# A change to a kernel

A Trainium2 kernel in Tile for eight cores. Each change is traced through the code before it is run; then its result is given, and at the end why.

## The inputs

From the reference program:

~~~python
kernel_name = 'mk_vit_tower_d1_tok_img4096_r4_60071d'
~~~

The reference program's inputs, by name, type and shape, before any split over the cores:

~~~text
x: bfloat16 [16, 128, 64, 2]
L0_tok_log_dt: bfloat16 [128]
L0_tok_B: bfloat16 [128, 64, 2]
L0_tok_inv_A_real: bfloat16 [128, 64]
L0_tok_A_imag: bfloat16 [128, 64]
L0_attn_wq: bfloat16 [4096, 1024]
L0_attn_wk: bfloat16 [1024, 1024]
L0_attn_wv: bfloat16 [1024, 1024]
L0_attn_wo: bfloat16 [1024, 4096]
L0_ffn_W: bfloat16 [1024, 1024]
L0_ffn_bias: bfloat16 [1024]
L0_ffn_A: bfloat16 [16, 16, 1024]
L0_ffn_Bf: bfloat16 [16, 1024, 16]
L0_ffn_coeffs: bfloat16 [16]
L0_ffn_scales: bfloat16 [16]
~~~

## The kernel

This version passes the check below.

~~~python
import math
from contextlib import ExitStack
import numpy as np
from concourse import mybir
from concourse.libnrt import CoreAddress
from concourse.replica_groups import get_dma_mask_from_physical, logical_to_physical_core_id
F32 = mybir.dt.float32
BF = mybir.dt.bfloat16
I32 = mybir.dt.int32
ACT = mybir.ActivationFunctionType
ALU = mybir.AluOpType
AX = mybir.AxisListType
ET = mybir.EngineType
R8 = ("core_a", "core_b", "hbm")
GROUPS = [list(range(8))]
MAGIC = 12582912.0
TURN = 4294967296.0
NK = 18
def input_shard_spec():
    return {
        "x": (None, R8, None, None),
        "L0_tok_log_dt": (R8,),
        "L0_tok_B": (R8, None, None),
        "L0_tok_inv_A_real": (R8, None),
        "L0_tok_A_imag": (R8, None),
        "L0_attn_wq": (R8, None),
        "L0_attn_wk": (R8, None),
        "L0_attn_wv": (R8, None),
        "L0_attn_wo": (R8, None),
        "L0_ffn_W": (R8, None),
        "L0_ffn_Bf": (None, R8, None),
    }
def _to_rank0(arm):
    rank = arm.logical % 8
    phys = [logical_to_physical_core_id(arm.logical - rank + r, arm.node_id_4) for r in range(8)]
    masks = [get_dma_mask_from_physical(p, phys[0]) for p in phys]
    return rank, CoreAddress.from_physical(phys[0]), masks
def _consts():
    import ml_dtypes
    p = np.arange(128)
    im = p >= 64
    inv = 1.0 / 10000.0 ** (np.arange(0, 128, 2, dtype=np.float64) / 128)
    ang = np.arange(128)[None, :] * inv[p % 64][:, None]
    f = np.zeros((128, 384), np.float32)
    f[:, 0:128] = np.cos(ang).T
    f[:, 128:256] = (np.sin(ang) * np.where(p < 64, -1.0, 1.0)[:, None]).T
    f[:, 256:384] = np.where(np.arange(128)[None, :] <= p[:, None], 0.0, -1e30)
    b = np.zeros((128, 256), np.float32)
    b[:, 0:128] = np.eye(128)
    b[:, 128:256] = 1.0 / 1024
    def q(t):
        return np.int64(t * TURN).astype(np.uint32).view(np.int32)
    k = np.concatenate([128 * np.arange(8), 128 * np.arange(8), [1, 1]])
    c = np.zeros((128, 128), np.int32)
    c[:, 0:7] = 2 ** np.arange(7)
    c[:, 7:25] = k
    c[:, 25:33] = q(0.25)
    c[:64, 41] = q(0.25)
    c[64:, 42] = q(0.75)
    c[:, 43] = np.where(im, q(0.5), q(0.25))
    g = c.view(np.float32)
    g[:, 44:62] = k
    g[:, 62:69] = 2.0 ** np.arange(7)
    g[:, 70] = np.where(im, 0.0, -1.0)
    g[:, 71] = np.where(im, 1.0, 0.0)
    g[:, 72] = 1e-5
    g[:, 73] = 1.0
    g[:, 74] = -0.5
    return f, b.astype(ml_dtypes.bfloat16), c
def kernel(tc, ins, outs):
    nc = tc.nc
    ctx = ExitStack()
    V, S, G, T = nc.vector, nc.scalar, nc.gpsimd, nc.tensor
    out = outs[0]
    cf_np, cb_np, ci_np = _consts()
    cf_d = nc.inline_tensor(cf_np, name="cst_f")
    cb_d = nc.inline_tensor(cb_np, name="cst_b")
    ci_d = nc.inline_tensor(ci_np, name="cst_i")
    with tc.sbuf_pool(name="const", bufs=1) as cp, tc.sbuf_pool(
        name="work", bufs=2
    ) as wp, tc.sbuf_pool(name="nat", bufs=7) as np_, tc.psum_pool(name="mm", bufs=4) as pmm, tc.psum_pool(
        name="sc", bufs=2
    ) as psc, tc.psum_pool(name="tr", bufs=2) as ptr:
        cf = cp.tile([128, 384], F32, name="cf")
        cb = cp.tile([128, 256], BF, name="cb")
        ci = cp.tile([128, 128], I32, name="ci")
        cif = ci[:].bitcast(F32)
        ident = cb[:, 0:128]
        ones = cb[:, 128:256]
        eps = cif[:, 72:73]
        cmask = cf[:, 256:384]
        wv_all = cp.tile([128, 8, 8, 128], BF, name="wv_all")
        wk_all = cp.tile([128, 8, 8, 128], BF, name="wk_all")
        wq_all = [cp.tile([128, 8, 8, 128], BF, name=f"wq_all{j}") for j in range(4)]
        wo_all = [cp.tile([128, 8, 8, 128], BF, name="wo_all0")]
        xT = cp.tile([128, 8, 2, 8, 16], BF, name="xT")
        shared = [wv_all, wk_all, *wq_all, *wo_all, xT]
        bias_b = cp.tile([128, 1024], BF, name="bias_b")
        early = tc.sbuf_pool(name="early", bufs=1)
        ep = early.__enter__()
        ctx.enter_context(tc.manual_schedule(engines={ET.PE, ET.Activation, ET.DVE, ET.Pool, ET.SP}))
        ld_b = ep.tile([128, 16], BF, name="ld_b")
        prm_b = ep.tile([16, 4, 2, 64], BF, name="prm_b")
        xn = ep.tile([128, 2, 2, 128], BF, name="xn")
        nat = {}
        def load_nat(name, ap, eng=nc.sync):
            t = np_.tile([128, 1024], BF, name="nat")
            eng.dma_start(out=t[:], in_=ap)
            nat[name] = t
        def load_a(i, nm, eng):
            eng.dma_start(out=prm_b[:, i], in_=ins[nm][:, :].unsqueeze(1).to_broadcast([16, 2, 64]))
        nc.sync.dma_start(out=ld_b[:], in_=ins["L0_tok_log_dt"][:].partition_broadcast(128))
        S.dma_start(out=cb[:], in_=cb_d[:, :])
        load_a(0, "L0_tok_inv_A_real", nc.sync)
        load_a(1, "L0_tok_A_imag", S)
        nc.sync.dma_start(out=ci[:], in_=ci_d[:, :])
        S.dma_start(
            out=prm_b[:, 2:4].rearrange("h a b n -> h (a b n)").rearrange("h (a f) -> h a f", a=2),
            in_=ins["L0_tok_B"][:, :, :].rearrange("h n r -> h (n r)").unsqueeze(1).to_broadcast([16, 2, 128]),
        )
        load_nat("wk", ins["L0_attn_wk"][:, :])
        xrow = ins["x"][:, :, :, :].rearrange("c h n r -> (c h) (n r)").rearrange("(t p) f -> p t f", p=128)
        for t in range(2):
            nc.sync.dma_start(out=xn[:, t], in_=xrow[:, t].unsqueeze(1).to_broadcast([128, 2, 128]))
        load_nat("wv", ins["L0_attn_wv"][:, :])
        for j in range(4):
            load_nat(f"wq{j}", ins["L0_attn_wq"][j * 128 : (j + 1) * 128, :])
            if j == 1:
                nc.sync.dma_start(out=cf[:], in_=cf_d[:, :])
        load_nat("wo0", ins["L0_attn_wo"][:, 0:1024])
        snds = {}
        wkp = []
        mrow = ep.tile([128, 128], BF, name="mrow")
        def keep_warm(n):
            p = pmm.tile([128, 512], F32, name="mm")
            for _ in range(n):
                T.matmul(p[:], lhsT=ident, rhs=nat["wk"][:, 0:512], start=True, stop=True)
        def centre_sum(name):
            dst = snds[name] = np_.tile([128, 1024], BF, name="snd")
            nm = snds[name + "m"] = wp.tile([128, 1], F32, name="nmean")
            S.activation(dst[:], nat[name][:], ACT.Copy, scale=-1.0 / 1024, accum_out=nm[:])
        def centre(name, eng=V):
            w = nat[name]
            eng.tensor_scalar(w[:], w[:], snds[name + "m"][:], None, op0=ALU.add)
        def flip(name, pool=ptr):
            p = snds[name + "p"] = pool.tile([128, 1024], BF, name="tr" if pool is ptr else "mm")
            for a in range(8):
                T.transpose(p[:, a * 128 : (a + 1) * 128], nat[name][:, a * 128 : (a + 1) * 128], ident)
        def flip_wk():
            V.tensor_scalar(mrow[:], ones, snds["wkm"][:], 1024.0, op0=ALU.mult, op1=ALU.mult)
            for q in range(2):
                p = pmm.tile([128, 512], F32, name="mm")
                for i in range(4):
                    a = q * 4 + i
                    o = p[:, i * 128 : (i + 1) * 128]
                    T.matmul(o, lhsT=nat["wk"][:, a * 128 : (a + 1) * 128], rhs=ident, start=True, stop=False)
                    T.matmul(o, lhsT=mrow[:], rhs=ident, start=False, stop=True)
                wkp.append(p)
        def evict_wk():
            for q in range(2):
                S.activation(snds["wk"][:, q * 512 : (q + 1) * 512], wkp[q][:], ACT.Copy)
        def evict(name, eng):
            if name not in snds:
                snds[name] = np_.tile([128, 1024], BF, name="snd")
            p = snds.pop(name + "p")
            if eng is V:
                V.tensor_copy(snds[name][:], p[:])
            else:
                S.activation(snds[name][:], p[:], ACT.Copy)
        def ag(cc, k, dst, src):
            inc = cc.remote_dma_broadcast_einops(
                dst[:].rearrange("p r a o -> p r (a o)"), src[:], remote_sem=cc.sems[k], repeat="R p f -> S p R f"
            )
            cc.wait_inc(cc.sems[k], inc, acquire=[dst[:]])
        cm1 = tc.collective(replica_groups=GROUPS, shared_outs=[t[:] for t in shared], sems=8)
        cc1 = cm1.__enter__()
        sem_of = {"wk": 0, "wv": 2, "wq0": 3, "wq1": 4, "wq2": 5, "wq3": 6, "wo0": 7}
        dst_of = {"wk": wk_all, "wv": wv_all, "wo0": wo_all[0]}
        dst_of.update({f"wq{j}": wq_all[j] for j in range(4)})
        def send1(name):
            ag(cc1, sem_of[name], dst_of[name], snds.pop(name))
        sm = ep.tile([128, 24, 16], F32, name="sm")
        def s_(i, n=1):
            return sm[:, i] if n == 1 else sm[:, i : i + n]
        dt = s_(0)
        S.activation(dt, ld_b[:], ACT.Exp)
        pt = psc.tile([128, 512], F32, name="sc")
        pb = pmm.tile([128, 512], F32, name="mm")
        def spread(o, lhsT):
            T.matmul(o, lhsT=lhsT, rhs=ident[0:16, 0:16], start=True, stop=True)
        for k in range(2):
            spread(pt[:, k * 16 : (k + 1) * 16], prm_b[:, k].rearrange("h a n -> h (a n)"))
        bri = prm_b[:, 2:4].rearrange("h a b n -> h (a b n)").rearrange("h (m r) -> h m r", r=2)
        for i, r in enumerate((0, 1, 0)):
            spread(pb[:, i * 16 : (i + 1) * 16], bri[:, :, r])
        ar, prm, t0, t1 = s_(1), s_(2, 4), s_(6), s_(7)
        ai = s_(2)
        Fi = ep.tile([128, 16], I32, name="Fi")
        S.activation(ar, pt[:, 0:16], ACT.Exp)
        V.tensor_copy(ai, pt[:, 16:32])
        centre_sum("wk")
        V.scalar_tensor_tensor(t0, in0=ai, scalar=TURN / (2 * math.pi), in1=dt, op0=ALU.mult, op1=ALU.mult)
        V.tensor_scalar(t1, t0, MAGIC * TURN, MAGIC * TURN, op0=ALU.add, op1=ALU.subtract)
        V.tensor_tensor(Fi[:], t0, t1, op=ALU.subtract)
        dar = s_(8)
        V.scalar_tensor_tensor(dar, in0=ar, scalar=-1.0, in1=dt, op0=ALU.mult, op1=ALU.mult)
        V.tensor_copy(s_(3, 3).rearrange("p a h -> p (a h)"), pb[:, 0:48])
        xri = ep.tile([128, 2, 16, 16, 2], BF, name="xri")
        px = psc.tile([128, 512], F32, name="sc")
        for t in range(2):
            for r in range(2):
                T.matmul(
                    px[:, (r * 2 + t) * 128 : (r * 2 + t + 1) * 128],
                    lhsT=xn[:, t].rearrange("p a f -> p (a f)").rearrange("p (m r) -> p m r", r=2)[:, :, r],
                    rhs=ident,
                    start=True,
                    stop=True,
                )
        FK = ep.tile([128, 7, 16], I32, name="FK")
        pa = ep.tile([128, NK, 16], I32, name="pa")
        G.tensor_tensor(
            FK[:], Fi[:].unsqueeze(1).to_broadcast([128, 7, 16]),
            ci[:, 0:7].unsqueeze(2).to_broadcast([128, 7, 16]), op=ALU.mult,
        )
        NM = NK + 7
        pm = ep.tile([128, NM, 16], F32, name="pm")
        G.tensor_tensor(
            pm[:], dar.unsqueeze(1).to_broadcast([128, NM, 16]),
            cif[:, 44 : 44 + NM].unsqueeze(2).to_broadcast([128, NM, 16]), op=ALU.mult,
        )
        G.tensor_tensor(
            pa[:], Fi[:].unsqueeze(1).to_broadcast([128, NK, 16]),
            ci[:, 7:25].unsqueeze(2).to_broadcast([128, NK, 16]), op=ALU.mult,
        )
        G.tensor_tensor(pa[:], pa[:], ci[:, 25:43].unsqueeze(2).to_broadcast([128, NK, 16]), op=ALU.add)
        sq, hs_, ri, pab = s_(9, 2), s_(11), s_(12), s_(13, 2)
        al, be, al2 = s_(15), s_(16), s_(17)
        side = [
            lambda: V.tensor_tensor(sq, s_(1, 2), s_(1, 2), op=ALU.mult),
            lambda: V.tensor_tensor(hs_, s_(9), s_(10), op=ALU.add),
            lambda: V.tensor_scalar(hs_, hs_, 0.5, None, op0=ALU.mult),
            lambda: V.reciprocal(ri, hs_),
            lambda: V.tensor_tensor(sq, s_(1, 2), ri.unsqueeze(1).to_broadcast([128, 2, 16]), op=ALU.mult),
            lambda: V.tensor_tensor(pab, sq, s_(3, 2), op=ALU.mult),
            lambda: V.tensor_tensor(al, s_(14), s_(13), op=ALU.subtract),
            lambda: V.tensor_tensor(pab, sq, s_(4, 2), op=ALU.mult),
            lambda: V.tensor_tensor(be, s_(13), s_(14), op=ALU.add),
            lambda: V.tensor_copy(al2, al),
        ]
        ph = ep.tile([128, 128, 16], I32, name="ph")
        V.tensor_copy(ph[:, 0], ci[:, 43:44].to_broadcast([128, 16]))
        for f in side[:3]:
            f()
        for e in range(7):
            k = 1 << e
            V.tensor_tensor(
                ph[:, k : 2 * k], ph[:, 0:k], FK[:, e].unsqueeze(1).to_broadcast([128, k, 16]), op=ALU.add
            )
            side[3 + e]()
            if e == 2:
                flip_wk()
        S.activation(pm[:], pm[:], ACT.Exp)
        mf = ep.tile([128, 16, 64], F32, name="mf", tag="dm")
        mb = ep.tile([128, 16, 128], BF, name="mb")
        G.memset(mf[:, :, 0], 1.0)
        def grow(o, e, hs=slice(0, 16)):
            k = 1 << e
            G.tensor_tensor(
                o, mf[:, hs, 0:k],
                pm[:, NK + e, hs].unsqueeze(2).to_broadcast([128, hs.stop - hs.start, k]), op=ALU.mult,
            )
        SC = 2 * math.pi / TURN * (1 - 2.0**-22)
        zs = ep.tile([128, NK, 16], F32, name="zs")
        vb = ep.tile([128, 16, 128], BF, name="vb")
        S.activation(zs[:], pa[:], ACT.Sin, scale=SC)
        evict_wk()
        for r in range(2):
            S.activation(
                xri[:, r].rearrange("p h c t -> p c h t"),
                px[:, r * 256 : (r + 1) * 256]
                .rearrange("p (c h) -> p c h", c=16)
                .unsqueeze(3)
                .to_broadcast([128, 16, 16, 2]),
                ACT.Copy,
            )
        for e in range(6):
            if e == 5:
                send1("wk")
            k = 1 << e
            grow(mf[:, :, k : 2 * k], e)
        for i in range(2):
            grow(mb[:, i * 8 : i * 8 + 8, 64:128], 6, slice(i * 8, i * 8 + 8))
        for k in range(2):
            bs = slice(k * 64, k * 64 + 64)
            S.activation(vb[:, :, bs], ph[:, bs].rearrange("p b h -> p h b"), ACT.Sin, scale=SC)
        S.activation(mb[:, 0:8, 0:64], mf[:, 0:8], ACT.Copy)
        G.tensor_copy(mb[:, 8:16, 0:64], mf[:, 8:16])
        flip("wv", pmm)
        flip("wq0", pmm)
        evict("wv", S)
        evict("wq0", S)
        V.tensor_tensor(zs[:], zs[:], pm[:, 0:NK], op=ALU.mult)
        X = zs[:, 16:18]
        V.tensor_tensor(X, X, cif[:, 70:72].unsqueeze(2).to_broadcast([128, 2, 16]), op=ALU.add)
        xa, xb = s_(9, 2), s_(11, 2)
        V.tensor_tensor(xa, X, s_(15, 2), op=ALU.mult)
        V.tensor_tensor(xb, X, s_(16, 2), op=ALU.mult)
        V.tensor_tensor(s_(20), s_(9), s_(10), op=ALU.add)
        V.tensor_tensor(s_(21), s_(11), s_(12), op=ALU.subtract)
        V.tensor_copy(s_(22), s_(20))
        wa = ep.tile([128, 4, 8, 16], F32, name="wa")
        z2 = zs[:, 0:16].rearrange("p (z a) h -> p z a h", z=2)
        for k in range(2):
            V.tensor_tensor(
                wa[:, 2 * k : 2 * k + 2], s_(20 + k, 2).unsqueeze(2).to_broadcast([128, 2, 8, 16]), z2, op=ALU.mult
            )
        Wb = ep.tile([128, 2, 16, 8], BF, name="Wb")
        V.tensor_tensor(Wb[:, 0].rearrange("p h a -> p a h"), wa[:, 0], wa[:, 1], op=ALU.add)
        V.tensor_tensor(Wb[:, 1].rearrange("p h a -> p a h"), wa[:, 2], wa[:, 3], op=ALU.subtract)
        P = ep.tile([128, 2, 16, 16, 8], BF, name="P")
        def product(r, k, n):
            hs = slice(k * n, k * n + n)
            V.tensor_tensor(
                P[:, r, hs].rearrange("p h c a -> p (h c a)"),
                xri[:, r, hs].rearrange("p h c t -> p (h c) t").unsqueeze(2).to_broadcast([128, n * 16, 4, 2]),
                Wb[:, r, hs].unsqueeze(2).to_broadcast([128, n, 16, 8]),
                op=ALU.mult,
            )
        def decay(hs, eng):
            eng.tensor_tensor(vb[:, hs], vb[:, hs], mb[:, hs], op=ALU.mult)
        xs = ep.tile([128, 16, 8, 16], BF, name="xs", tag="dm")
        def kernel_mm(q):
            pk = pmm.tile([128, 512], F32, name="mm")
            for i in range(4):
                h = q * 4 + i
                for r in range(2):
                    T.matmul(
                        pk[:, i * 128 : (i + 1) * 128],
                        lhsT=vb[:, h, :],
                        rhs=P[:, r, h].rearrange("p c a -> p (c a)"),
                        start=r == 0,
                        stop=r == 1,
                    )
            return pk
        def kernel_out(q, pk, eng, half=None):
            o = xs[:, :, :, q * 4 : q * 4 + 4]
            i_ = pk[:].rearrange("p (h c a) -> p c a h", h=4, a=8)
            if half is not None:
                o, i_ = o[:, 8 * half : 8 * half + 8], i_[:, 8 * half : 8 * half + 8]
            if eng is V:
                V.tensor_copy(o, i_)
            else:
                S.activation(o, i_, ACT.Copy)
        decay(slice(8, 12), G)
        product(0, 0, 8)
        product(1, 0, 8)
        decay(slice(0, 8), V)
        keep_warm(13)
        pk = [kernel_mm(0), kernel_mm(1)]
        for q in (2, 3):
            product(0, q, 4)
            product(1, q, 4)
            if q == 3:
                decay(slice(12, 16), V)
            pk.append(kernel_mm(q))
        for q in range(3):
            kernel_out(q, pk[q], S)
        for k in range(2):
            kernel_out(3, pk[3], V if k else S, k)
        inc = cc1.remote_dma_broadcast_einops(
            xT[:].rearrange("p r c a h -> p r (c a h)"),
            xs[:].rearrange("p (s c) a h -> p s (c a h)", s=8),
            remote_sem=cc1.sems[1],
            rearrange="R p s f -> s p R f",
        )
        cc1.wait_inc(cc1.sems[1], inc, acquire=[xT[:]])
        for j in (1, 2, 3):
            flip(f"wq{j}", ptr if j < 3 else pmm)
        keep_warm(6)
        for j in (1, 2, 3):
            evict(f"wq{j}", V)
        for nm in ("wv", "wq0"):
            send1(nm)
        S.activation(s_(23), s_(0), ACT.Exp)
        early.__exit__(None, None, None)
        late = tc.sbuf_pool(name="late", bufs=1)
        lp = late.__enter__()
        lw = ctx.enter_context(tc.sbuf_pool(name="latew", bufs=2))
        l3 = ctx.enter_context(tc.sbuf_pool(name="late3", bufs=3))
        A_n = lp.tile([128, 2, 1024], BF, name="A_n")
        nc.sync.dma_start(out=A_n[:], in_=ins["L0_ffn_A"][:, :, :].rearrange("(t e) r d -> (e r) t d", t=2))
        load_nat("ww", ins["L0_ffn_W"][:, :])
        nc.sync.dma_start(out=bias_b[:], in_=ins["L0_ffn_bias"][:].partition_broadcast(128))
        Bf_n = lp.tile([128, 16, 16], BF, name="Bf_n")
        nc.sync.dma_start(out=Bf_n[:], in_=ins["L0_ffn_Bf"][:, :, :].rearrange("e o r -> o e r"))
        wer = lp.tile([128, 4], BF, name="wer")
        for t in range(2):
            for i, nm in enumerate(("L0_ffn_coeffs", "L0_ffn_scales")):
                nc.sync.dma_start(
                    out=wer[:, 2 * i + t : 2 * i + t + 1],
                    in_=ins[nm][8 * t : 8 * t + 8].unsqueeze(1).to_broadcast([8, 16]).unsqueeze(2),
                )
        for j in range(1, 4):
            load_nat(f"wo{j}", ins["L0_attn_wo"][:, j * 1024 : (j + 1) * 1024])
        def prep(nm, ev=V):
            flip(nm)
            evict(nm, ev)
        xc = cp.tile([128, 8, 2, 8, 16], BF, name="xc")
        xcf = xc[:].rearrange("p a c r h -> p a (c r h)")
        xsq = lp.tile([128, 2, 8, 128], BF, name="xsq")
        xsum = lp.tile([128, 2, 256], BF, name="xsum")
        Vt = cp.tile([128, 2, 1024], BF, name="Vt")
        x4 = Vt[:, 0, :].rearrange("p (a t) -> p a t", a=4)
        for c in range(2):
            v = [xT[:, :, c, 4 * k : 4 * k + 4, :].rearrange("p r a h -> p a r h") for k in range(2)]
            V.tensor_tensor(
                x4[:, :, c * 128 : (c + 1) * 128].rearrange("p a (r h) -> p a r h", r=8), v[0], v[1], op=ALU.add
            )
        V.tensor_tensor(x4[:, 0:2], x4[:, 0:2], x4[:, 2:4], op=ALU.add)
        V.tensor_tensor(xsum[:, 0], x4[:, 0], x4[:, 1], op=ALU.add)
        cosr = cp.tile([128, 2, 128], F32, name="cosr")
        sinr = cp.tile([128, 2, 128], BF, name="sinr")
        cos2 = cosr[:].rearrange("p c s -> p (c s)").unsqueeze(1).to_broadcast([128, 2, 256])
        sin2 = sinr[:].rearrange("p c s -> p (c s)").unsqueeze(1).to_broadcast([128, 2, 256])
        def two(ap):
            return ap.rearrange("p (k t) -> p k t", k=2)
        def project(w, g0, direct=False, mid=None):
            p = pmm.tile([128, 512], F32, name="mm")
            for i in range(2):
                for a in range(8):
                    T.matmul(
                        p[:, i * 256 : (i + 1) * 256],
                        lhsT=w[:, g0 + i, a, :],
                        rhs=xT[:, :, :, a, :].rearrange("p r c h -> p c r h") if direct else xcf[:, a, :],
                        start=a == 0,
                        stop=a == 7,
                    )
                if mid and i == 0:
                    mid()
            return p
        def rope(dst, p):
            rope2(dst, p, rope1(p))
        def rope1(p):
            qs = lw.tile([128, 512], BF, name="qs")
            S.activation(qs[0:64, :], p[64:128, :], ACT.Copy)
            S.activation(qs[64:128, :], p[0:64, :], ACT.Copy)
            return qs
        def rope2(dst, p, qs):
            m1 = lw.tile([128, 512], BF, name="m1")
            V.tensor_tensor(two(m1[:]), two(p[:]), cos2, op=ALU.mult)
            V.tensor_tensor(two(qs[:]), two(qs[:]), sin2, op=ALU.mult)
            G.tensor_tensor(dst, qs[:], m1[:], op=ALU.add)
        Kt = cp.tile([128, 8, 256], BF, name="Kt")
        def kdst(g):
            return Kt[:, g : g + 2, :].rearrange("p g t -> p (g t)")
        pk = [project(wk_all, 0, True)]
        pst = psc.tile([128, 512], F32, name="sc")
        T.matmul(pst[:, 0:256], lhsT=ones, rhs=xsum[:, 0], start=True, stop=True)
        meanb = lp.tile([128, 2, 128], BF, name="meanb")
        mT = cp.tile([128, 2], F32, name="mT")
        S.activation(meanb[:].rearrange("p c t -> p (c t)"), pst[:, 0:256], ACT.Copy)
        for c in range(2):
            V.tensor_tensor(
                xc[:, :, c],
                xT[:, :, c].rearrange("p r a h -> p a r h"),
                meanb[:, c].unsqueeze(1).to_broadcast([128, 8, 128]),
                op=ALU.subtract,
            )
        xcc = [xcf[:, :, c * 128 : (c + 1) * 128] for c in range(2)]
        S.activation(xsq[:, 0], xcc[0], ACT.Square)
        V.tensor_tensor(xsq[:, 1], xcc[1], xcc[1], op=ALU.mult)
        V.tensor_tensor(xsq[:, :, 0:4], xsq[:, :, 0:4], xsq[:, :, 4:8], op=ALU.add)
        V.tensor_tensor(xsq[:, :, 0:2], xsq[:, :, 0:2], xsq[:, :, 2:4], op=ALU.add)
        V.tensor_tensor(xsum[:, 1].rearrange("p (c t) -> p c t", c=2), xsq[:, :, 0], xsq[:, :, 1], op=ALU.add)
        pk.append(project(wk_all, 2, True))
        pk.append(project(wk_all, 4))
        pvar = psc.tile([128, 512], F32, name="sc")
        for c in range(2):
            T.matmul(pvar[:, 2 + c : 3 + c], lhsT=meanb[:, c, :], rhs=ident[:, 0:1], start=True, stop=True)
            T.matmul(
                pvar[:, c : c + 1], lhsT=xsum[:, 1, c * 128 : (c + 1) * 128], rhs=ones[:, 0:1], start=True, stop=True
            )
        rT = cp.tile([128, 2], F32, name="rT")
        V.tensor_scalar(rT[:], pvar[:, 0:2], 1e-5, None, op0=ALU.add)
        G.tensor_tensor(rT[:], rT[:], cif[:, 74:75].to_broadcast([128, 2]), op=ALU.pow)
        V.tensor_copy(mT[:], pvar[:, 2:4])
        diag = lp.tile([128, 2, 128], F32, name="diag")
        for c in range(2):
            V.tensor_scalar(diag[:, c], ident, rT[:, c : c + 1], None, op0=ALU.mult)
        ptab = psc.tile([128, 512], F32, name="sc")
        def tables():
            for i in range(2):
                for c in range(2):
                    T.matmul(
                        ptab[:, (2 * i + c) * 128 : (2 * i + c + 1) * 128], lhsT=cf[:, i * 128 : (i + 1) * 128],
                        rhs=diag[:, c], start=True, stop=True,
                    )
        pk.append(project(wk_all, 6, mid=tables))
        qk = [rope1(pk[0])]
        V.tensor_copy(cosr[:].rearrange("p c s -> p (c s)"), ptab[:, 0:256])
        S.activation(sinr[:].rearrange("p c s -> p (c s)"), ptab[:, 256:512], ACT.Copy)
        qk.append(rope1(pk[1]))
        rope2(kdst(0), pk[0], qk[0])
        rope2(kdst(2), pk[1], qk[1])
        send1("wq1")
        for i in (2, 3):
            rope(kdst(2 * i), pk[i])
        send1("wq2")
        send1("wq3")
        def lora_centre(t):
            nm = wp.tile([128, 1], F32, name="nmean")
            S.activation(xsq[:, 0].rearrange("p a t -> p (a t)"), A_n[:, t], ACT.Copy, scale=-1.0 / 1024, accum_out=nm[:])
            V.tensor_scalar(A_n[:, t], A_n[:, t], nm[:], None, op0=ALU.add)
        for c in range(2):
            for q in range(2):
                p = pmm.tile([128, 512], F32, name="mm")
                for a in range(8):
                    T.matmul(
                        p[:],
                        lhsT=xcf[:, a, c * 128 : (c + 1) * 128],
                        rhs=wv_all[:, q * 4 : q * 4 + 4, a, :],
                        start=a == 0,
                        stop=a == 7,
                    )
                o = Vt[:, c, q * 512 : (q + 1) * 512]
                if q:
                    V.tensor_scalar(o, p[:], rT[:, c : c + 1], None, op0=ALU.mult)
                else:
                    S.activation(o, p[:], ACT.Copy, scale=rT[:, c : c + 1])
                if c + q == 1:
                    lora_centre(c)
        centre_sum("ww")
        centre("ww")
        attnT = lp.tile([128, 8, 4, 256], BF, name="attnT")
        scl = 1.0 / math.sqrt(128.0)
        units = [(j, g) for j in range(4) for g in (0, 2, 4, 6)]
        N = len(units)
        pq, Qs, PR, SU, PT, PO = {}, {}, {}, {}, {}, {}
        def proj(u):
            j, g = units[u]
            pq[u] = project(wq_all[j], g)
        def rope_a(u):
            pq[u] = pq[u], rope1(pq[u])
        def rope_b(u):
            Qs[u] = l3.tile([128, 512], BF, name="Q")
            rope2(Qs[u][:], *pq.pop(u))
        def ropeq(u):
            Qs[u] = l3.tile([128, 512], BF, name="Q")
            rope(Qs[u][:], pq.pop(u))
        def blk(i, c):
            return slice(i * 256 + c * 128, i * 256 + c * 128 + 128)
        IC = [(i, c) for i in range(2) for c in range(2)]
        def scores(u):
            j, g = units[u]
            ps = psc.tile([128, 512], F32, name="sc")
            Q = Qs.pop(u)
            for i, c in IC:
                T.matmul(
                    ps[:, blk(i, c)],
                    lhsT=Q[:, blk(i, c)],
                    rhs=Kt[:, g + i, c * 128 : (c + 1) * 128],
                    start=True,
                    stop=True,
                )
            return ps
        def softmax(u, ps):
            s = lw.tile([128, 512], F32, name="s")
            mx = l3.tile([128, 4], F32, name="mx")
            pr = l3.tile([128, 512], BF, name="pr")
            su = l3.tile([128, 4], F32, name="su")
            for n, (i, c) in enumerate(IC):
                V.tensor_tensor_reduce(
                    out=s[:, blk(i, c)],
                    in0=ps[:, blk(i, c)],
                    in1=cmask,
                    scale=-scl,
                    scalar=3.0e38,
                    op0=ALU.add,
                    op1=ALU.min,
                    accum_out=mx[:, n : n + 1],
                )
            for n, (i, c) in enumerate(IC):
                S.activation(
                    pr[:, blk(i, c)], s[:, blk(i, c)], ACT.Exp, scale=-1.0, bias=mx[:, n : n + 1],
                    accum_out=su[:, n : n + 1],
                )
            PR[u], SU[u] = pr, su
        def normalise(u):
            su = SU.pop(u)
            V.reciprocal(su[:], su[:])
            b = PR[u][:].rearrange("p (n k) -> p n k", n=4)
            G.tensor_tensor(b, b, su[:].unsqueeze(2).to_broadcast([128, 4, 128]), op=ALU.mult)
        def transpose(u):
            pT = ptr.tile([128, 1024], BF, name="tr")
            pr = PR.pop(u)
            for i, c in IC:
                T.transpose(pT[:, blk(i, c)], pr[:, blk(i, c)], ident)
            PT[u] = lw.tile([128, 512], BF, name="prT")
            V.tensor_copy(PT[u][:], pT[:, 0:512])
        def pv(u):
            j, g = units[u]
            po = psc.tile([128, 512], F32, name="sc")
            pT = PT.pop(u)
            for i, c in IC:
                T.matmul(
                    po[:, blk(i, c)],
                    lhsT=Vt[:, c, (g + i) * 128 : (g + i + 1) * 128],
                    rhs=pT[:, blk(i, c)],
                    start=True,
                    stop=True,
                )
            PO[u] = po
        def out_copy(u):
            j, g = units[u]
            if u % 2:
                V.tensor_copy(attnT[:, g : g + 2, j, :], two(PO.pop(u)[:]))
            else:
                S.activation(attnT[:, g : g + 2, j, :], two(PO.pop(u)[:]), ACT.Copy)
        cc3 = {}
        def open2():
            for j in (1, 2, 3):
                tag = ("wv_all", "wk_all", "wq_all0")[j - 1]
                wo_all.append(cp.tile([128, 8, 8, 128], BF, name=f"wo_all{j}", tag=tag))
            cc3["ww"] = cp.tile([128, 8, 8, 128], BF, name="ww_all", tag="wq_all1")
            cc3["cm"] = tc.collective(
                replica_groups=GROUPS, shared_outs=[*(t[:] for t in wo_all[1:]), cc3["ww"][:]], sems=4
            )
            cc3["cc"] = cc3["cm"].__enter__()
        def wo_piece(j):
            prep(f"wo{j}")
            ag(cc3["cc"], j - 1, wo_all[j], snds.pop(f"wo{j}"))
        BwT = lp.tile([128, 2, 128], BF, name="BwT")
        wern = lp.tile([128, 2], F32, name="wern")
        def lora():
            V.tensor_tensor(wern[:], wer[:, 0:2], wer[:, 2:4], op=ALU.mult)
            p = ptr.tile([128, 1024], BF, name="tr")
            for t in range(2):
                T.transpose(
                    p[:, t * 128 : (t + 1) * 128], Bf_n[:, 8 * t : 8 * t + 8, :].rearrange("o e r -> o (e r)"), ident
                )
            for t in range(2):
                V.tensor_scalar(
                    BwT[:, t, :], p[:, t * 128 : (t + 1) * 128], wern[:, t : t + 1], None, op0=ALU.mult
                )
        def ww_piece(q):
            s_ww = snds["ww"]
            p = ptr.tile([128, 512], F32, name="tr")
            for i in range(4):
                a = q * 4 + i
                o = p[:, i * 128 : (i + 1) * 128]
                T.matmul(o, lhsT=nat["ww"][:, a * 128 : (a + 1) * 128], rhs=ident, start=True, stop=False)
                for t in range(2):
                    T.matmul(o, lhsT=A_n[:, t, a * 128 : (a + 1) * 128], rhs=BwT[:, t, :], start=False, stop=t == 1)
            V.tensor_copy(s_ww[:, q * 512 : (q + 1) * 512], p[:])
            if q:
                ag(cc3["cc"], 3, cc3["ww"], s_ww)
                cc3["cm"].__exit__(None, None, None)
        pw = {}
        CH = [(jj, g) for jj in range(4) for g in range(8)]
        def wo_cols(q):
            return (q * 4, 4) if q < 2 else (q * 2, 2)
        def wo_mm(c, q, n):
            b, k = wo_cols(q)
            if n == 0:
                pw[c, q] = pmm.tile([128, 512], F32, name="mm")
            jj, g = CH[n]
            T.matmul(
                pw[c, q][:, 0 : k * 128],
                lhsT=attnT[:, g, jj, c * 128 : (c + 1) * 128],
                rhs=wo_all[g // 2][:, b : b + k, (g % 2) * 4 + jj, :],
                start=n == 0,
                stop=False,
            )
        def residual(c, q):
            b, k = wo_cols(q)
            for i in range(k):
                T.matmul(
                    pw[c, q][:, i * 128 : (i + 1) * 128],
                    lhsT=xcf[:, b + i, c * 128 : (c + 1) * 128],
                    rhs=ident,
                    start=False,
                    stop=i == k - 1,
                )
        early_wo = [(0, q, n) for q in range(2) for n in range(24)]
        def fill(k):
            for _ in range(min(k, len(early_wo))):
                wo_mm(*early_wo.pop(0))
        proj(0)
        proj(1)
        ropeq(0)
        prep("wo0")
        send1("wo0")
        cm1.__exit__(None, None, None)
        proj(2)
        ropeq(1)
        for u in range(N + 3):
            if u < N:
                ps = scores(u)
            if 0 <= u - 3 < N and u % 2:
                out_copy(u - 3)
            if 0 <= u - 1 < N:
                normalise(u - 1)
            if u + 2 < N:
                rope_a(u + 2)
            if u < N:
                softmax(u, ps)
            if 0 <= u - 2 < N:
                transpose(u - 2)
            if 0 <= u - 3 < N and u % 2 == 0:
                out_copy(u - 3)
            if u + 2 < N:
                rope_b(u + 2)
            if u + 3 < N:
                proj(u + 3)
            else:
                fill(8 if u < N else 12)
            if u == 5:
                open2()
                wo_piece(1)
            elif u == 6:
                wo_piece(2)
            elif u == 7:
                wo_piece(3)
            elif u == 8:
                lora()
            elif u in (9, 10):
                ww_piece(u - 9)
            if 0 <= u - 2 < N:
                pv(u - 2)
        ww_all = cc3["ww"]
        fill(99)
        for q in range(2):
            for n in range(24, 32):
                wo_mm(0, q, n)
            residual(0, q)
        x2Ts = [np_.tile([128, 1024], BF, name="nat") for _ in range(2)]
        oss = [np_.tile([128, 1024], BF, name="nat")]
        x2a = lp.tile([128, 2, 1024], BF, name="x2a", tag="A_n")
        og = [cp.tile([128, 8, 1024], BF, name=f"og{c}", tag=f"wq_all{c + 2}") for c in range(2)]
        st, mv, rs, h2b = {}, {}, {}, {}
        V.memset(og[1][:], 0.0)
        def raw(c, q):
            b, k = wo_cols(q)
            b, k = b * 128, k * 128
            if q == 0:
                st[c] = wp.tile([128, 2 + c, 6], F32, name=f"st{c}")
                h2b[c] = cp.tile([128, 1024], F32, name=f"h2b{c}", tag=("Kt", "Vt")[c])
            S.activation(x2a[:, c, b : b + k], pw[c, q][:, 0:k], ACT.Copy)
            V.bn_stats(st[c][:, q - (q > 1), :], pw[c, q][:, 0:k])
        def bias(c, q):
            b, k = wo_cols(q)
            b = slice(b * 128, (b + k) * 128)
            V.scalar_tensor_tensor(
                h2b[c][:, b], in0=pw[c, q][:, 0 : k * 128], scalar=mT[:, c : c + 1], in1=bias_b[:, b], op0=ALU.add,
                op1=ALU.add,
            )
        def norm2(c):
            mv = wp.tile([128, 2], F32, name="mv")
            V.bn_aggr(mv[:], st[c][:])
            rs[c] = wp.tile([128, 1], F32, name="rs")
            G.tensor_tensor(rs[c][:], mv[:, 1:2], eps, op=ALU.add)
            G.tensor_tensor(rs[c][:], rs[c][:], cif[:, 74:75], op=ALU.pow)
        def x2t(c, q):
            b, k = wo_cols(q)
            p = ptr.tile([128, 1024], BF, name="tr")
            for i in range(k):
                T.transpose(p[:, i * 128 : (i + 1) * 128], x2a[:, c, (b + i) * 128 : (b + i + 1) * 128], ident)
            S.activation(x2Ts[c][:, b * 128 : (b + k) * 128], p[:, 0 : k * 128], ACT.Copy)
        def ffn_mm(c, q, n, p, chunks):
            x2T = x2Ts[c][:].rearrange("p (a t) -> p a t", a=8)
            for a in chunks:
                T.matmul(
                    p[:, 0:n], lhsT=x2T[:, a, :], rhs=ww_all[:, q * n // 128 : (q + 1) * n // 128, a, :],
                    start=a == 0, stop=a == 7,
                )
        def ffn(c, q, n=512, p=None):
            cols = slice(q * n, q * n + n)
            os_ = oss[0][:, cols] if c == 0 else og[1][:, 0, cols]
            if p is None:
                p = psc.tile([128, 512], F32, name="sc")
                ffn_mm(c, q, n, p, range(6))
            ffn_mm(c, q, n, p, range(6, 8))
            V.scalar_tensor_tensor(
                os_, in0=p[:, 0:n], scalar=rs[c][:], in1=h2b[c][:, cols], op0=ALU.mult, op1=ALU.add
            )
            return os_
        with tc.collective(replica_groups=GROUPS, shared_outs=[o[:] for o in og], sems=6) as cc2:
            dst = out[:, :, :].rearrange("(r c) t d -> c t r d", c=2)
            def send(c, q, os_):
                k = c * 2 + q
                qs = slice(q * 512, q * 512 + 512)
                inc = cc2.remote_dma_broadcast_einops(
                    og[c][:, :, qs], os_, remote_sem=cc2.sems[k], repeat="R p f -> S p R f"
                )
                cc2.wait_inc(cc2.sems[k], inc, acquire=[og[c][:, :, qs]])
                nc.sync.dma_start(out=dst[c][:, :, qs], in_=og[c][:, :, qs])
            def send_p2p():
                for arm in tc.SwitchCoreId([ET.Pool], n=256):
                    rank, to, masks = _to_rank0(arm)
                    for q in range(4):
                        qs = slice(q * 256, q * 256 + 256)
                        if rank:
                            cc2.remote_dma(
                                og[1][:, rank, qs], og[1][:, 0, qs], remote_sem=cc2.sems[2 + q], pid=to.pnc,
                                routing_id=to.rid, dma_engine_mask=masks[rank],
                            )
                        else:
                            cc2.wait_inc(
                                cc2.sems[2 + q], sum(m.bit_count() for m in masks[1:]), acquire=[og[1][:, 1:8, qs]]
                            )
            def store_last():
                for arm in tc.SwitchCoreId([ET.SP], n=256):
                    if _to_rank0(arm)[0] == 0:
                        for q in range(4):
                            qs = slice(q * 256, q * 256 + 256)
                            nc.sync.dma_start(out=dst[1][:, :, qs], in_=og[1][:, :, qs])
            for q in range(2):
                raw(0, q)
            norm2(0)
            for q in range(2):
                bias(0, q)
            early_wo.extend((1, 0, n) for n in range(32))
            fill(2)
            x2t(0, 0)
            fill(5)
            x2t(0, 1)
            fill(32)
            residual(1, 0)
            raw(1, 0)
            bias(1, 0)
            early_wo.extend((1, 2, n) for n in range(32))
            for q in range(2):
                send(0, q, ffn(0, q))
            x2t(1, 0)
            fill(32)
            residual(1, 2)
            raw(1, 2)
            bias(1, 2)
            early_wo.extend((1, 3, n) for n in range(32))
            fill(8)
            x2t(1, 2)
            fill(24)
            residual(1, 3)
            raw(1, 3)
            norm2(1)
            bias(1, 3)
            pf = [psc.tile([128, 512], F32, name="sc") for _ in range(2)]
            ffn_mm(1, 0, 256, pf[0], range(6))
            x2t(1, 3)
            ffn_mm(1, 1, 256, pf[1], range(6))
            for q in range(4):
                if q > 1:
                    pf.append(pmm.tile([128, 512], F32, name="mm"))
                    ffn_mm(1, q, 256, pf[q], range(6))
                ffn(1, q, 256, pf[q])
            send_p2p()
            store_last()
        ctx.close()
        late.__exit__(None, None, None)
~~~

## The check

Each version is built for the chip and then run in the instruction-level simulator with its race detector on. The run must end, and the outputs must be finite and agree with the reference within bounds. A version can fail by a data race, a semaphore race, a deadlock, NaN or inf, wrong values, a read of memory that it has not written, or a refusal by the build. The simulator fills memory that was never written with NaN and refuses most reads of bytes that still belong to an earlier tile. Tile gives a tile its slot at its first write; tiles of one tag take their slots in the order in which the code first writes them, while other ready work may be reordered; a deadlock over slots is found when the kernel is built.

## Change 1, to the kernel above

~~~diff
--- before.py
+++ after.py
@@ -111,10 +111,10 @@
             eng.dma_start(out=prm_b[:, i], in_=ins[nm][:, :].unsqueeze(1).to_broadcast([16, 2, 64]))
         nc.sync.dma_start(out=ld_b[:], in_=ins["L0_tok_log_dt"][:].partition_broadcast(128))
         S.dma_start(out=cb[:], in_=cb_d[:, :])
+        load_a(1, "L0_tok_A_imag", nc.sync)
         load_a(0, "L0_tok_inv_A_real", nc.sync)
-        load_a(1, "L0_tok_A_imag", S)
         nc.sync.dma_start(out=ci[:], in_=ci_d[:, :])
-        S.dma_start(
+        nc.sync.dma_start(
             out=prm_b[:, 2:4].rearrange("h a b n -> h (a b n)").rearrange("h (a f) -> h a f", a=2),
             in_=ins["L0_tok_B"][:, :, :].rearrange("h n r -> h (n r)").unsqueeze(1).to_broadcast([16, 2, 128]),
         )
@@ -127,7 +127,6 @@
             load_nat(f"wq{j}", ins["L0_attn_wq"][j * 128 : (j + 1) * 128, :])
             if j == 1:
                 nc.sync.dma_start(out=cf[:], in_=cf_d[:, :])
-        load_nat("wo0", ins["L0_attn_wo"][:, 0:1024])
         snds = {}
         wkp = []
         mrow = ep.tile([128, 128], BF, name="mrow")
@@ -188,8 +187,9 @@
         pb = pmm.tile([128, 512], F32, name="mm")
         def spread(o, lhsT):
             T.matmul(o, lhsT=lhsT, rhs=ident[0:16, 0:16], start=True, stop=True)
-        for k in range(2):
-            spread(pt[:, k * 16 : (k + 1) * 16], prm_b[:, k].rearrange("h a n -> h (a n)"))
+        pa_ = ptr.tile([128, 512], F32, name="tr")
+        for k, p in ((1, pa_), (0, pt)):
+            spread(p[:, 0:16], prm_b[:, k].rearrange("h a n -> h (a n)"))
         bri = prm_b[:, 2:4].rearrange("h a b n -> h (a b n)").rearrange("h (m r) -> h m r", r=2)
         for i, r in enumerate((0, 1, 0)):
             spread(pb[:, i * 16 : (i + 1) * 16], bri[:, :, r])
@@ -197,7 +197,7 @@
         ai = s_(2)
         Fi = ep.tile([128, 16], I32, name="Fi")
         S.activation(ar, pt[:, 0:16], ACT.Exp)
-        V.tensor_copy(ai, pt[:, 16:32])
+        V.tensor_copy(ai, pa_[:, 0:16])
         centre_sum("wk")
         V.scalar_tensor_tensor(t0, in0=ai, scalar=TURN / (2 * math.pi), in1=dt, op0=ALU.mult, op1=ALU.mult)
         V.tensor_scalar(t1, t0, MAGIC * TURN, MAGIC * TURN, op0=ALU.add, op1=ALU.subtract)
@@ -298,7 +298,6 @@
         flip("wv", pmm)
         flip("wq0", pmm)
         evict("wv", S)
-        evict("wq0", S)
         V.tensor_tensor(zs[:], zs[:], pm[:, 0:NK], op=ALU.mult)
         X = zs[:, 16:18]
         V.tensor_tensor(X, X, cif[:, 70:72].unsqueeze(2).to_broadcast([128, 2, 16]), op=ALU.add)
@@ -355,7 +354,7 @@
         product(0, 0, 8)
         product(1, 0, 8)
         decay(slice(0, 8), V)
-        keep_warm(13)
+        keep_warm(10)
         pk = [kernel_mm(0), kernel_mm(1)]
         for q in (2, 3):
             product(0, q, 4)
@@ -363,10 +362,9 @@
             if q == 3:
                 decay(slice(12, 16), V)
             pk.append(kernel_mm(q))
-        for q in range(3):
-            kernel_out(q, pk[q], S)
-        for k in range(2):
-            kernel_out(3, pk[3], V if k else S, k)
+        for q in range(4):
+            kernel_out(q, pk[q], V if q == 2 else S)
+        evict("wq0", S)
         inc = cc1.remote_dma_broadcast_einops(
             xT[:].rearrange("p r c a h -> p r (c a h)"),
             xs[:].rearrange("p (s c) a h -> p s (c a h)", s=8),
@@ -400,7 +398,7 @@
                     out=wer[:, 2 * i + t : 2 * i + t + 1],
                     in_=ins[nm][8 * t : 8 * t + 8].unsqueeze(1).to_broadcast([8, 16]).unsqueeze(2),
                 )
-        for j in range(1, 4):
+        for j in range(4):
             load_nat(f"wo{j}", ins["L0_attn_wo"][:, j * 1024 : (j + 1) * 1024])
         def prep(nm, ev=V):
             flip(nm)
@@ -758,8 +756,7 @@
             mv = wp.tile([128, 2], F32, name="mv")
             V.bn_aggr(mv[:], st[c][:])
             rs[c] = wp.tile([128, 1], F32, name="rs")
-            G.tensor_tensor(rs[c][:], mv[:, 1:2], eps, op=ALU.add)
-            G.tensor_tensor(rs[c][:], rs[c][:], cif[:, 74:75], op=ALU.pow)
+            G.scalar_tensor_tensor(rs[c][:], in0=mv[:, 1:2], scalar=1e-5, in1=cif[:, 74:75], op0=ALU.add, op1=ALU.pow)
         def x2t(c, q):
             b, k = wo_cols(q)
             p = ptr.tile([128, 1024], BF, name="tr")
@@ -811,9 +808,10 @@
             def store_last():
                 for arm in tc.SwitchCoreId([ET.SP], n=256):
                     if _to_rank0(arm)[0] == 0:
-                        for q in range(4):
-                            qs = slice(q * 256, q * 256 + 256)
-                            nc.sync.dma_start(out=dst[1][:, :, qs], in_=og[1][:, :, qs])
+                        for rows in (slice(0, 1), slice(1, 8)):
+                            for q in range(4):
+                                qs = slice(q * 256, q * 256 + 256)
+                                nc.sync.dma_start(out=dst[1][:, rows, qs], in_=og[1][:, rows, qs])
             for q in range(2):
                 raw(0, q)
             norm2(0)
~~~

### Trace

1. The hunks, in order.
   - `prm_b` loads: `load_a(1)` and the `L0_tok_B` load move from the ACT queue to SP, and `load_a(1)` now precedes `load_a(0)`.
   - The early `wo0` load goes (tag `nat`, 7 slots).
   - `pa_`, a new tile of tag `tr` (2 slots), takes the `k=1` spread, and `ai` is copied from it.
   - `evict("wq0", S)` moves from after `evict("wv", S)` to after the four `kernel_out` calls (tags `mm` and `snd`).
   - `keep_warm` goes from 13 to 10.
   - `kernel_out` uses S for q = 0, 1, 3 and V for q = 2, with no halves.
   - The late loop loads `wo0` to `wo3`.
   - `norm2` fuses two Pool instructions into one `G.scalar_tensor_tensor`.
   - `store_last` makes eight stores instead of four, with row 0 first.

2. The `prm_b` loads. Index 1 is still written by `load_a(1,...)`, index 0 by `load_a(0,...)`, and indices 2:4 by the B load. The regions are disjoint, and the spreads read each one by tile dependency. The Trainium skill says SP and ACT both issue through hardware descriptor generation, and neither of these loads casts or accumulates. Nothing depends on completion order between them.

3. `pa_`. Shape [128, 512] F32 is 2048 bytes, one bank, the same size as `[128, 1024]` BF of tag `tr`. The lhsT is `prm_b[:, k]` as [16, 128] and the rhs is `ident[0:16, 0:16]`, giving [128, 16] into `p[:, 0:16]`. With k = 1 it goes to `pa_`, with k = 0 to `pt`. Then `S.activation(ar, pt[:, 0:16], ACT.Exp)` and `V.tensor_copy(ai, pa_[:, 0:16])` read exactly the written columns. The old `pt[:, 16:32]` has no other reader. `pa_` is the first `tr` tile; the next ones, the `wq1` and `wq2` flips, come long after its only reader. The loop name `p` is local to each helper, so nothing captures it. `pa` remains a separate name.

4. The `nat` tag. Before: wk, wv, wq0 to wq3, wo0, then ww as the 8th. Now six early tiles, ww as 7th, wo0 8th, wo1 9th, wo2 10th, wo3 11th, x2Ts and oss 12th to 14th.
   - ww finds an unused slot.
   - wo0 needs one release. The last use of wk is `keep_warm(6)`, earlier in code and not dependent on any late load.
   - wo1, wo2 and wo3 need three more of the six early tiles, all of whose flips come earlier.
   - x2Ts and oss come after all the `wo` pieces and `ww_piece`.
   - `prep("wo0")` reads `nat["wo0"]` after the late loop has set it, and at j = 0 the slice is columns 0:1024, as before.

5. The `snd` tag. First writes run wk, wv, wq0, wq1, wq2, wq3, ww, wo0, and so on. The moved wq0 eviction still precedes the wq1 eviction, so the order is unchanged. `send1("wq0")` stays after the eviction.

6. The `mm` tag: does the late eviction starve its four slots? First writes: pb in slot 0, wkp in 1 and 2, wv in 3, wq0 in 0 once `pb[:, 0:48]` is copied out. `keep_warm(10)` takes one wkp slot after `evict_wk`, say 1, and pk0 takes the other, 2. pk1 and pk2 take slots 3 and 1, freed by `evict("wv", S)` and by the end of the warm matmuls. Live now: wq0, pk0, pk1, pk2, all four. pk3 must wait for a release.

7. Can that release come? ACT order is `evict wv`, `kernel_out(0)`, `kernel_out(1)`, `kernel_out(3)`, `evict wq0`. `kernel_out(0)` needs pk0, written by `kernel_mm(0)`, and xs's slot of tag `dm`, held by mf, whose last readers are the copies into `mb`, all earlier. So ACT evicts pk0 while PE waits, and pk3 takes slot 2. `kernel_out(1)` needs pk1; `kernel_out(2)` on V follows the products and `decay(slice(12, 16), V)`, none of which waits on pk3. `kernel_out(3)` needs pk3, which needed only pk0. Then wq0 is released.

8. Would fixed rotation change this? Counting tiles modulo four puts pk2 (the 9th) in wq0's slot. PE would then wait for `evict wq0`, which stands behind `kernel_out(3)` on ACT, which needs pk3 behind pk2 on PE: a cycle. But slots come from a free pool at the first write, so pk2 takes whichever slot is free; step 6 has one. The code-order list also has pk3 before `kernel_out(0)`, but the two are on different engines, and `manual_schedule(engines=...)` names engines, so order per engine is the plain reading. How that mode takes slots is not printed, which leaves some risk.

9. Evictions. Per q, `o = xs[:, :, :, q*4 : q*4+4]` covers all 16 values of c with no half, so q = 0 to 3 fills all 16 h columns. The output for q = 2 on V is disjoint from those on ACT, and pk tiles that are live together are in different banks, so no PSUM collision arises. `V.tensor_copy` reading PSUM and writing BF SBUF is legal. The broadcast reads all of xs after both engines. After it, `flip("wq3", pmm)` and `keep_warm(6)` need two slots, and all evictions precede them.

10. `norm2`. `in0=mv[:, 1:2]`, scalar 1e-5 and `in1=cif[:, 74:75]` (value -0.5) give (var + 1e-5)^-0.5, the same value as the two old steps. All operands are [128, 1] F32 in SBUF, so Pool touches no PSUM. Dropping the first instruction also drops an in-place read-modify-write. `pow` already runs on Pool in `tensor_tensor`. Whether Pool accepts the three-operand form is something the Trainium skill does not say; the printed lines show no refusal. `eps` becomes an unused name only.

11. `store_last`. `dst[1]` is indexed t, r, d, and `og[1]` p, r, d; both take `[:, rows, qs]`. Could row 0 be stored early? Its bytes come from `ffn(1, q, 256, ...)` on V into `og[1][:, 0, cols]`, a tracked write. On rank 0 no peer writes row 0: senders use `og[1][:, rank, qs]` with rank 1 to 7. Rows 1:8 come under `wait_inc(..., acquire=[og[1][:, 1:8, qs]])`, matching the second four stores exactly. The union covers rows 0 to 7 and columns 0 to 1023 once each.

12. Weighing. No data hazard or wrong value follows from the changed lines. The riskiest new access is pk3's first write with wq0 still holding an `mm` slot; `kernel_out(0)` standing before `evict("wq0", S)` on ACT closes it by freeing pk0. Next is the Pool form in `norm2`. The forecast is a pass, with a slot deadlock at build as the main alternative.

Verdict before the run: it passes the check (chance of passing: 73 in 100).

### Result

The version was refused by the build.

~~~text
ValueError: I-1723: Engine Pool is invalid for TensorScalarPtr instruction. Must be DVE. A scalar_tensor_tensor runs only on the Vector engine (DVE), and the compiler refuses the program. Use nc.vector.scalar_tensor_tensor
~~~

## Trying a fix

Step 10 of the trace found the operation and left open whether Pool takes the three-operand form. The message settles that: I-1723 refuses TensorScalarPtr on Engine Pool, which is `G.scalar_tensor_tensor` in `norm2`, the only such call on `G`. Pool needs its two `tensor_tensor` steps back, since `pow` is proven there.

~~~diff
--- before.py
+++ after.py
@@ -757,5 +757,6 @@
             V.bn_aggr(mv[:], st[c][:])
             rs[c] = wp.tile([128, 1], F32, name="rs")
-            G.scalar_tensor_tensor(rs[c][:], in0=mv[:, 1:2], scalar=1e-5, in1=cif[:, 74:75], op0=ALU.add, op1=ALU.pow)
+            G.tensor_tensor(rs[c][:], mv[:, 1:2], eps, op=ALU.add)
+            G.tensor_tensor(rs[c][:], rs[c][:], cif[:, 74:75], op=ALU.pow)
         def x2t(c, q):
             b, k = wo_cols(q)
~~~

The two restored lines are those of the passing kernel, with `eps` still defined, so the refusal goes and (var + 1e-5)^-0.5 is unchanged. No tile or slot is added. The refusal may have hidden a second fault: the four `mm` slots while `evict("wq0", S)` stands behind `kernel_out(3)`, or the eight stores of `store_last`. By the count of free slots pk3 gets the slot of pk0, so a pass is more likely than a deadlock. Chance of passing: 77 in 100.

The patched version passed the check.

The pass confirms the cause: with the Pool instruction split again, the build accepts the version and the check finds no second fault; the patched version was not run on a chip. The patch cures the fault and gives up only the fusion in `norm2`. "Pool needs its two `tensor_tensor` steps back" is too strong: the add could go to Vector, as `V.tensor_scalar` does for `rT`.

## Why change 1 failed

The rule that decides the case comes from the build: a `scalar_tensor_tensor` runs only on the Vector engine. The refusal concerns the pairing of instruction form and engine. Values, shapes, memories and order play no part in it. Before the change these lines were protected because both steps on Pool were `tensor_tensor`, and every printed `scalar_tensor_tensor` was issued on `V`.

On a chip. The build refuses this version, so no program exists and nothing reaches a chip.

The trace in hindsight. Step 10 went wrong. It reached the right line but rested legality on two things that do not settle it: "All operands are [128, 1] F32 in SBUF" and "`pow` already runs on Pool in `tensor_tensor`". It named the open point, then closed it with "the printed lines show no refusal", which is closing on the absence of a rule. An ALU operation proven in one instruction form proves nothing about another form.

The printed code offered a hint: before the change the compute on `G` was `tensor_tensor`, `memset` and `tensor_copy`, and nothing of the three-operand form. That pattern raises the risk but does not prove the rule.

Step 12 then ranked a slot deadlock as "the main alternative" ahead of this. The patched version keeps the moved `evict("wq0", S)` and passed, so that worry did not come true.

To carry over. When an edit fuses Pool instructions into one, check that Pool supports that instruction form, not only the ALU operations in it; `scalar_tensor_tensor` is accepted on the Vector engine alone.
